# Cross-attention, ternary feed-forward network and gated recurrent layer over 16 batches

A Trainium2 kernel in raw Bass, and a series of changes to it. Each change is traced through the code, then its result is given.

The kernel runs as software-pipelined phases over 16 batches: normalisation with query and key projection (`turn_p`), softmax attention (`turn_a`), a quantised feed-forward block (`turn_b`) and a gated recurrence with output (`turn_cd`). `pipeline` gives every engine the same sequence of turns, in which a stage works on the batch that entered that many turns earlier, first as peeled turns, then as a `Fori` loop, then as a tail. Queries and keys are split into three bf16 parts, stored to DRAM, and reloaded by `load_stacks` as 96 contraction rows of `qst` and `kst`; row 96 of `qst` carries the negated maximum. Engines are ordered only by counting semaphores: a producer adds 1 per step, or 16 per DMA, and `done` waits for the count that frees a buffer or PSUM bank. The eight banks of `PS` are shared out by phase and step.

## The inputs

The reference program's inputs, by name, type and shape:

~~~text
x: float32 [16, 128, 256]
ctx_1024: float32 [16, 128, 256]
L0_xattn_Wq: float32 [256, 256]
L0_xattn_Wk: float32 [256, 256]
L0_xattn_Wv: float32 [256, 256]
L0_xattn_Wo: float32 [256, 256]
L0_ffn_ln1_g: float32 [256]
L0_ffn_ln1_b: float32 [256]
L0_ffn_w1: float32 [1024, 256]
L0_ffn_b1: float32 [1024]
L0_ffn_ln2_g: float32 [1024]
L0_ffn_ln2_b: float32 [1024]
L0_ffn_w2: float32 [256, 1024]
L0_ffn_b2: float32 [256]
L1_xattn_ifgate_w: float32 [16, 768]
L1_xattn_ifgate_b: float32 [16]
L1_xattn_outnorm_w: float32 [256]
L1_ffn_weight: float32 [256, 256]
L1_ffn_gate_w: float32 [8, 256]
L1_ffn_lora_U: float32 [8, 16, 256]
L1_ffn_lora_V: float32 [8, 256, 16]
~~~

## The kernel

This version passes the check below. Parts that the changes do not touch are left out, as marked.

~~~python
from contextlib import ExitStack
import concourse.bass as bass
from concourse import mybir
F32 = mybir.dt.float32
BF16 = mybir.dt.bfloat16
ALU = mybir.AluOpType
ACT = mybir.ActivationFunctionType
AX_X = mybir.AxisListType.X
NB, S, D = 16, 128, 256
KC = D // 128
H0, DH0 = 16, 16
H1, DH1 = 8, 32
F = 1024
FC = F // 128
E, R = 8, 16
ER = E * R
NM = D + ER + E
EPS = 1e-5
MAGIC = 12582912.0
PARTS = 3
STACK = 6 * DH0
LOADED = 7 * 16
STORED = 2 * 16
GP = 2
NG = NB // GP
class Turn:
    def __init__(self, b, slot, used):
        self.b, self.slot, self.used = b, slot, used
def peeled(t, n, unroll, stages):
    return [Turn(b, b % unroll, b // unroll) if 0 <= b < n else None for b in range(t, t - stages, -1)]
def pipeline(eng, n, unroll, stages, turn, head=4, first=0, tail=True):
    for t in range(first, head):
        turn(*peeled(t, n, unroll, stages))
    with eng.Fori(head // unroll, n // unroll, 1) as j:
        for u in range(unroll):
            turn(*[Turn(j * unroll + u - s, (u - s) % unroll, j + (u - s) // unroll) for s in range(stages)])
    if tail:
        for t in range(n, n + stages - 1):
            turn(*peeled(t, n, unroll, stages))
def done(eng, sem, at, count, per=1, extra=0):
    if isinstance(at.b, int) and per * (at.b + count) + extra <= 0:
        return
    eng.wait_ge(sem, (at.b + count) * per + extra)
class Chain:
    def __init__(self, eng, sem, per):
        self.eng, self.sem, self.per = eng, sem, per
    def start(self, at):
        self.base, self.n = at.b * self.per, 0
    def mark(self, ins):
        self.n += 1
        ins.then_inc(self.sem, 1)
        return self.base + self.n
    def link(self, ins):
        self.eng.wait_ge(self.sem, self.mark(ins))
    def end(self):
        assert self.n == self.per, (self.n, self.per)
def build(nc, A):
    ctx = ExitStack()
    with ctx:
        def sb(name, shape, dt=F32):
            return ctx.enter_context(nc.sbuf_tensor(name, shape, dt))
        def sem(name):
            return ctx.enter_context(nc.semaphore(name))
        scr_q = nc.dram_tensor("scr_q", [NG, PARTS, GP, 128, KC * S], BF16, kind="Internal").ap()
        scr_k = nc.dram_tensor("scr_k", [NG, PARTS, GP, 128, KC * S], BF16, kind="Internal").ap()
        X = sb("X", [128, NB, D])
        CTXT = sb("CTXT", [128, KC, NB * S])
        QT = sb("QT", [128, KC, NB * S])
# ... lines 69 to 102 left out
        negm = sb("negm", [128, H0], BF16)
        negmT = [sb(f"negmT{i}", [H0, S], BF16) for i in range(2)]
        yT = sb("yT", [128, 512]); rl = sb("rl", [128, H0])
        yb = sb("yb", [128, D]); yT2 = sb("yT2", [128, KC, S])
        PS = ctx.enter_context(nc.psum_tensor("PS", [128, 8, 512], F32))
        s_wqk = sem("qk_weights_loaded"); s_w = sem("other_weights_loaded")
        s_wvo = sem("vo_weights_loaded"); s_w12 = [sem(f"ffn_weights_loaded{i}") for i in range(2)]
        s_const = sem("constants_ready"); s_cc = sem("constants_chain")
        s_wq = sem("ternary_chain")
        s_wsum = sem("weight_sums_ready"); s_wtot = sem("weight_totals_ready")
        s_tern = sem("ternary_ready")
        p_x = [sem(f"p_x_loaded{i}") for i in range(4)]
        p_st = sem("p_stats_chain"); p_ve = sem("p_variance_ready"); p_rs = sem("p_rstd_ready")
# ... lines 116 to 128 left out
        x_v = A["x"].rearrange("b t d -> t b d")
        def chunks(w):
            return w.rearrange("(c p) n -> p c n", p=128)
        hb = 2 * [pT[:, 2 * i:2 * i + 2, :].rearrange("p a n -> p (a n)") for i in range(2)]
# ... lines 133 to 147 left out
        PRET = w1f[:].rearrange("p c n -> p (c n)")[0:2 * H1, :]
# ... lines 149 to 151 left out
        b_nm = sem("b_mean_ready"); b_sq = sem("b_squares_ready"); b_w2 = sem("b_variance2_ready")
        b_r2 = sem("b_rstd2_ready"); b_nb = sem("b_shift2_ready"); b_n2 = sem("b_normed_ready")
        b_g2 = sem("b_gained_ready"); b_h2 = sem("b_normed2_ready"); b_xb = sem("b_residual_biased")
        b_c3 = sem("b_absmax_chain"); b_s3 = sem("b_scale2_ready")
        b_u2 = sem("b_levels2_ready"); b_t8 = sem("b_levels2_transposed"); b_h2T = sem("b_h2T_ready")
        b_m2 = sem("b_down_done"); b_c4 = sem("b_out_chain"); b_w3 = sem("b_variance3_ready")
        b_r3 = sem("b_rstd3_ready"); b_n3 = sem("b_n3_ready"); b_t3 = sem("b_n3_transposed")
        b_QT = sem("b_QT_ready"); b_pre = sem("b_gates_projected"); b_PRE = sem("b_gates_ready")
        b_x = sem("b_x_updated"); b_c2 = sem("b_levels_chain")
        Ig = sb("Ig", [128, NB, H1]); spg = sb("spg", [128, NB, H1])
        eg = sb("eg", [128, NB, H1]); ug = sb("ug", [128, NB, H1])
        dg = sb("dg", [128, NB, H1]); th = sb("th", [128, NB, 2 * H1])
        preg = sb("preg", [128, NB, 2 * H1])
# ... lines 165 to 167 left out
        APARTS = sb("APARTS", [128, 4, S], BF16); MPARTS = sb("MPARTS", [128, 4, S], BF16)
# ... lines 169 to 202 left out
        def _(sp):
            def load_group(g):
                if g >= 4:
                    sp.wait_ge(p_ln, g - 3)
                    sp.wait_ge(p_k, g - 3)
                rows_g, cols_g = slice(g * GP, (g + 1) * GP), slice(g * GP * S, (g + 1) * GP * S)
                sp.dma_start(X[:, rows_g, :], x_v[:, rows_g, :]).then_inc(p_x[g % 4], 16)
                sp.dma_start(CTXT[:, :, cols_g], ctxT_v[:, :, cols_g]).then_inc(p_x[g % 4], 16)
            def load_weights(part):
                if part == 0:
                    sp.dma_start(w1f[:], chunks(A["w1T"])).then_inc(s_w12[0], 16)
                elif part == 1:
                    sp.dma_start(w2f[:], chunks(A["w2T"])).then_inc(s_w12[1], 16)
                elif part == 2:
                    sp.dma_start(rows[:], A["rows"].partition_broadcast(128)).then_inc(s_w, 16)
                else:
                    sp.dma_start(wg[:], chunks(A["wg"])).then_inc(s_w, 16)
                    sp.dma_start(wd[:], chunks(A["wd"])).then_inc(s_w, 16)
                    sp.dma_start(wlv[:], A["loraV"]).then_inc(s_w, 16)
            def store_parts(g):
                sp.wait_ge(p_low, g + 1)
                sp.wait_ge(p_parts, g + 1)
                for buf, scr in ((qpart, scr_q), (kpart, scr_k)):
                    sp.dma_start(scr[g].rearrange("n j p x -> p (n j) x"),
                                 buf[g % 2][:].rearrange("p n j x -> p (n j) x")).then_inc(p_stored[g % 2], 16)
            def load_stacks(at):
                done(sp, a_s2, at, -3, 4)
                done(sp, a_vm, at, -3)
                s = a_ld[at.slot]
                if isinstance(at.b, int):
                    g = at.b // GP
                    sp.wait_ge(p_stored[g % 2], (g // 2 + 1) * STORED)
                q, k = qst[at.slot], kst[at.slot]
                qd, kd = [scr[at.used * 2 + at.slot // 2, :, at.slot % 2].rearrange("n (i h) x -> n i (h x)", i=DH0)
                          for scr in (scr_q, scr_k)]
                for dst, src in ((q[0:48], qd[0:1].to_broadcast([3, DH0, H0 * S])), (k[0:48], kd),
                                 (q[48:80], qd[1:2].to_broadcast([2, DH0, H0 * S])), (k[48:80], kd[0:2]),
                                 (q[80:96], qd[2]), (k[80:96], kd[0])):
                    sp.dma_start(dst.rearrange("p h t -> p (h t)"), src).then_inc(s, 16)
                sp.dma_start(cTb[at.slot][:], ctxT_v[:, :, bass.ds(at.b * S, S)]).then_inc(s, 16)
            load_group(0)
            sp.dma_start(wqk[:], chunks(A["wqk"])).then_inc(s_wqk, 16)
            for g in range(1, 4):
                load_group(g)
            for g in range(NG):
                if g + 4 < NG:
                    load_group(g + 4)
                if g == NG - 5:
                    sp.dma_start(wvo[:], chunks(A["wvo"])).then_inc(s_wvo, 16)
                store_parts(g)
                if NG - 5 <= g < NG - 1:
                    load_stacks(Turn(g - NG + 5, g - NG + 5, 0))
            def turn_a(f, _b, _c):
                if f and not (isinstance(f.b, int) and f.b < 4):
                    if not isinstance(f.b, int) and f.slot == 0:
                        for i in range(2):
                            sp.wait_ge(p_stored[i], NG // 2 * STORED)
                    load_stacks(f)
                if f and isinstance(f.b, int) and 2 <= f.b < 6:
                    load_weights(f.b - 2)
            pipeline(sp, NB, 4, 3, turn_a, head=8)
            sp.wait_ge(c_z, 1)
            def load_c(at):
                done(sp, c_s, at, -1, 2)
                done(sp, c_pv, at, -1)
                s = c_ld[at.slot % 2]
                for h in range(4):
                    sp.dma_start(kBD[at.slot % 2][32 * h:32 * h + 32, h],
                                 ctxT_v[32 * h:32 * h + 32, :, bass.ds(at.b * S, S)]).then_inc(s, 16)
                sp.dma_start(vx2[at.slot % 2][:, :, 0:DH1],
                             A["ctx"][at.b].rearrange("t (h e) -> t h e", h=H1)).then_inc(s, 16)
            def store_out(at):
                sp.wait_ge(d_o, at.b + 1)
                sp.dma_start(A["out"][at.b], outb[at.slot % 2]).then_inc(d_st[at.slot % 2], 16)
            def turn_cd(a, _b, _c, _d, stored):
                if a:
                    load_c(a)
                if stored:
                    store_out(stored)
# ... lines 282 to 285 left out
        def _(pool):
            n = [0]
            def step(ins):
                n[0] += 1
                ins.then_inc(s_cc, 1)
                pool.wait_ge(s_cc, n[0])
            gp = nc.gpsimd
            step(gp.memset(mhalf[:], -0.5))
# ... lines 294 to 296 left out
            gp.memset(junk[:, 0:2], 0.0).then_inc(s_const, 1)
            pool.wait_ge(s_const, 1)
            def turn_p(f, _ln, _b):
                if f:
                    pool.wait_ge(p_ve, f.b + 1)
                    done(pool, p_ln, f, -1)
                    gp.tensor_tensor(rs[f.slot % 2][:], ve[f.slot % 2][:], mhalf[:, 0:GP], ALU.pow).then_inc(p_rs, 1)
# ... lines 304 to 312 left out
            gp.memset(junk[:, 0:2], 0.0).then_inc(s_const, 1)
            pool.wait_ge(s_const, 2)
            step(gp.affine_select(out=upper[:], in_=onesf[:], compare_op=ALU.is_ge, fill=0.0, base=0,
                                  pattern=[[1, 128]], channel_multiplier=-1))
# ... lines 317 to 331 left out
            def turn_b(n, a, b, p, c, d, e, f):
                if c:
                    pool.wait_ge(b_u1, c.b + 1)
                    gp.tensor_tensor(X[:, c.b, :], X[:, c.b, :], b2r, ALU.add).then_inc(b_xb, 1)
                if p:
                    pool.wait_ge(b_n2, p.b + 1)
                    gp.tensor_tensor(n2[p.slot], n2[p.slot], ln2g, ALU.mult).then_inc(b_g2, 1)
                    pool.wait_ge(b_g2, p.b + 1)
                    gp.tensor_tensor(n2[p.slot], n2[p.slot], ln2b, ALU.add).then_inc(b_h2, 1)
                if b:
                    z = sm2[b.slot]
                    pool.wait_ge(b_w2, b.b + 1)
                    gp.tensor_tensor(z[:, 3:4], z[:, 2:3], mhalf[:, 0:1], ALU.pow).then_inc(b_r2, 1)
                    pool.wait_ge(b_r2, b.b + 1)
                    gp.tensor_tensor(z[:, 4:5], z[:, 0:1], z[:, 3:4], ALU.mult).then_inc(b_nb, 1)
                if n:
                    pool.wait_ge(b_w1, n.b + 1)
                    gp.tensor_tensor(sm1[n.slot][:, 3:4], sm1[n.slot][:, 2:3], mhalf[:, 0:1], ALU.pow).then_inc(b_r1, 1)
                if d:
                    pool.wait_ge(b_w3, d.b + 1)
                    gp.tensor_tensor(sm4[d.slot][:, 3:4], sm4[d.slot][:, 2:3], mhalf[:, 0:1], ALU.pow).then_inc(b_r3, 1)
            for i in range(2):
                turn_b(*peeled(i, NB, 4, 8))
            pool.wait_ge(s_w, 16 * 4)
            pool.wait_ge(a_x, NB)
            pipeline(pool, NB, 4, 8, turn_b, head=8, first=2)
            def turn_cd(a, b, c, d):
                if c:
                    pool.wait_ge(d_w, c.b + 1)
                    gp.tensor_tensor(smd[:, 3:4], smd[:, 2:3], mhalf[:, 0:1], ALU.pow).then_inc(d_r, 1)
                if b:
                    pool.wait_ge(c_y, b.b + 1)
                    done(pool, c_x, b, 0)
                    gp.tensor_tensor(hd[:].rearrange("p (h e) -> p h e", h=H1), yc[:, :, 0:DH1],
                                     gain.rearrange("p (h e) -> p h e", h=H1), ALU.mult).then_inc(c_yg, 1)
                    pool.wait_ge(c_ms, b.b + 1)
                    gp.tensor_tensor(rr[:], ms[:], mhalf[:], ALU.pow).then_inc(c_rr, 1)
            pipeline(pool, NB, 4, 4, turn_cd)
        @block.vector
        def _(dve):
            v = nc.vector
            def take_wait(i=0):
                v.memset(spare[:, i:i + 1], 0.0)
            c1 = Chain(dve, p_st, 2)
            def turn_p(f, a, b, c):
                def parts(at, n):
                    bank, buf = ((4, kpart), (2, qpart))[n]
                    return (PS[:, bank + at.slot % 2, :].rearrange("p (c j t) -> p j c t", c=KC, j=GP),
                            [buf[at.slot % 2][:, i].rearrange("p j (c t) -> p j c t", c=KC) for i in range(PARTS)],
                            rest[n][:].rearrange("p (j c t) -> p j c t", j=GP, c=KC))
                def part_low(n):
                    _product, flat, r4 = parts(c, n)
                    dve.wait_ge(p_mid, c.b * 2 + n + 1)
                    return v.tensor_tensor(flat[2], r4, flat[1], ALU.subtract)
                def part_rest(n):
                    product, flat, r4 = parts(b, n)
                    dve.wait_ge(p_hi, b.b * 2 + n + 1)
                    v.tensor_tensor(r4, product, flat[0], ALU.subtract).then_inc(p_rest, 1)
                if a:
                    dve.wait_ge(p_rs, a.b + 1)
# ... lines 392 to 419 left out
            def wlink(ins):
                k[0] += 1
                ins.then_inc(s_wq, 1)
                dve.wait_ge(s_wq, k[0])
            def weight_means():
                dve.wait_ge(s_wtot, 1)
                wlink(v.tensor_scalar(wmean[:], PS[:, 7, 0:2], 1.0 / (D * F), 1e-5, ALU.mult, ALU.max))
                wlink(v.reciprocal(wscale[:], wmean[:]))
            def ternary_step(step):
                i = step // 3
                w, q = [t[:].rearrange("p c n -> p (c n)") for t in ((w1f, w1q), (w2f, w2q))[i]]
                if step % 3 == 0:
                    wlink(v.tensor_scalar(w, w, wscale[:, i:i + 1], MAGIC, ALU.mult, ALU.add))
                elif step % 3 == 1:
                    wlink(v.tensor_scalar(w, w, MAGIC, -1.0, ALU.subtract, ALU.max))
                else:
                    v.tensor_scalar(q, w, 1.0, None, ALU.min).then_inc(s_tern, 1)
            def sum_weights():
                dve.wait_ge(s_w, 16 * 4)
                wlink(v.tensor_scalar(gain, gain, 1.0, None, ALU.add))
                wlink(v.tensor_tensor(wg[:, KC:2 * KC, :], wg[:, KC:2 * KC, :], wg[:, 2 * KC:3 * KC, :], ALU.add))
            def turn_a(f, b, c):
                def take_max(hg):
                    dve.wait_ge(a_s1, f.b * 4 + hg + 1)
                    if hg == 0:
                        done(dve, a_nt, f, 0)
                    v.tensor_reduce(negm[:, 4 * hg:4 * hg + 4], PS[:, 2 + hg % 2, :].rearrange("p (h k) -> p h k", h=4),
                                    AX_X, ALU.max, negate=True).then_inc(a_mx, 1)
                if c:
                    y4 = PS[:, 6, :].rearrange("p (h e) -> p h e", h=H0)
                    dve.wait_ge(a_t4, c.b + 1)
                    v.reciprocal(rl[:], y4[:, :, DH0]).then_inc(a_rl, 1)
                    dve.wait_ge(a_rl, c.b + 1)
                    done(dve, a_t2, c, 0)
                    v.tensor_tensor(yb[:].rearrange("p (h e) -> p h e", h=H0), y4[:, :, 0:DH0],
                                    rl[:].unsqueeze(2).to_broadcast([128, H0, DH0]), ALU.mult).then_inc(a_y, 1)
                    if isinstance(c.b, int) and c.b == 3:
                        weight_means()
                if f:
                    take_max(0)
                    take_max(1)
                    take_max(2)
                    take_max(3)
                    dve.wait_ge(a_nt, f.b + 1)
                    if not (isinstance(f.b, int) and f.b < 2):
                        dve.wait_ge(a_row[f.slot % 2], (f.used * 2 + f.slot // 2) * 16)
                    v.tensor_copy(negmT[f.slot % 2][:], PS[0:H0, 6, 0:64].bitcast(BF16)).then_inc(a_n, 1)
                if c and isinstance(c.b, int) and 3 <= c.b < 6:
                    ternary_step(c.b - 3)
                if c and isinstance(c.b, int) and c.b == NB - 2:
                    for step in range(3, 6):
                        ternary_step(step)
                    sum_weights()
                if c:
                    dve.wait_ge(a_o, c.b + 1)
                    v.tensor_tensor(X[:, c.b, :], PS[:, 7, 256:512], X[:, c.b, :], ALU.add).then_inc(a_x, 1)
            pipeline(dve, NB, 4, 3, turn_a, head=8, tail=False)
            dve.wait_ge(s_w, 16 * 4)
# ... lines 478 to 481 left out
            def turn_b(n, a, b, _p, c, d, e, f):
                if b:
# ... lines 484 to 486 left out
                    v.scalar_tensor_tensor(out=hb[b.slot], in0=PS[:, 0:2, :].rearrange("p a n -> p (a n)"),
                                           scalar=sm1[b.slot][:, 7:8], in1=b1r, op0=ALU.mult, op1=ALU.add).then_inc(b_hb, 1)
                if a:
                    q2.start(a)
                    za = sm1[a.slot]
                    dve.wait_ge(b_r1, a.b + 1)
                    dve.wait_ge(b_c1, a.b * 3 + 3)
                    a_h1 = q2.mark(v.scalar_tensor_tensor(out=h1[:], in0=t1[:], scalar=za[:, 3:4], in1=ln1b,
                                                          op0=ALU.mult, op1=ALU.add))
                    dve.wait_ge(b_c2, a_h1)
                    a_max = q2.mark(v.tensor_reduce(za[:, 4:5], h1[:], AX_X, ALU.max, apply_absolute_value=True))
                if n:
                    q1.start(n)
                    zn = sm1[n.slot]
                    n_bn = q1.mark(v.bn_stats(zn[:, 8:14], X[:, n.b, :]))
                if a:
                    dve.wait_ge(b_c2, a_max)
                    a_unit = q2.mark(v.tensor_scalar(za[:, 5:6], za[:, 4:5], 1e-5, 1.0 / 127.0, ALU.max, ALU.mult))
                if e:
                    dve.wait_ge(b_r3, e.b + 1)
                    done(dve, b_t3, e, 0)
                    v.tensor_scalar(n3[:], X[:, e.b, :], sm4[e.slot][:, 0:1], sm4[e.slot][:, 3:4],
                                    ALU.subtract, ALU.mult).then_inc(b_n3, 1)
                if b:
                    dve.wait_ge(b_gl, b.b + 1)
                    v.tensor_scalar(zb[:, 0:1], gsum[b.slot][:], -1.0 / F, None, ALU.mult).then_inc(b_nm, 1)
                if a:
                    dve.wait_ge(b_c2, a_unit)
                    a_scale = q2.mark(v.reciprocal(za[:, 6:7], za[:, 5:6]))
                    v.tensor_scalar(za[:, 7:8], za[:, 5:6], wmean[:, 0:1], None, ALU.mult)
                    dve.wait_ge(b_c2, a_scale)
                    done(dve, b_t1, a, 0)
                    v.tensor_scalar(u1[:], h1[:], za[:, 6:7], MAGIC, ALU.mult, ALU.add).then_inc(b_u1, 1)
                    q2.end()
                if c:
                    q3.start(c)
                    zc = sm3[c.slot]
                    dve.wait_ge(b_h2, c.b + 1)
                    c_max = q3.mark(v.tensor_reduce(zc[:, 0:1], n2[c.slot], AX_X, ALU.max, apply_absolute_value=True))
# ... lines 526 to 529 left out
                if b:
                    dve.wait_ge(b_sq, b.b + 1)
                    v.tensor_scalar(zb[:, 2:3], gssq[b.slot][:], 1.0 / F, EPS, ALU.mult, ALU.add).then_inc(b_w2, 1)
                if c:
                    dve.wait_ge(b_c3, c_max)
                    c_unit = q3.mark(v.tensor_scalar(zc[:, 1:2], zc[:, 0:1], 1e-5, 1.0 / 127.0, ALU.max, ALU.mult))
                    dve.wait_ge(b_c3, c_unit)
                    v.reciprocal(zc[:, 3:4], zc[:, 1:2]).then_inc(b_s3, 1)
                    v.tensor_scalar(zc[:, 4:5], zc[:, 1:2], wmean[:, 1:2], None, ALU.mult)
                    q3.end()
                if n:
                    dve.wait_ge(b_c1, n_var)
                    v.tensor_scalar(zn[:, 2:3], zn[:, 1:2], 1.0 + EPS, EPS * EPS, ALU.mult, ALU.add).then_inc(b_w1, 1)
                if f:
                    dve.wait_ge(b_pre, f.b + 1)
                    v.tensor_copy(PRET[:, bass.ds(f.b * S, S)], PS[0:2 * H1, 3, 0:S]).then_inc(b_PRE, 1)
                if d:
# ... lines 547 to 550 left out
                    v.scalar_tensor_tensor(out=X[:, d.b, :], in0=PS[:, 2, 0:256], scalar=sm3[d.slot][:, 4:5], in1=X[:, d.b, :],
                                           op0=ALU.mult, op1=ALU.add).then_inc(b_x, 1)
                    dve.wait_ge(b_x, d.b + 1)
                    take_wait(1)
# ... lines 555 to 558 left out
                if n:
                    q1.mark(v.scalar_tensor_tensor(out=t1[:], in0=X[:, n.b, :], scalar=zn[:, 0:1], in1=ln1g,
                                                   op0=ALU.subtract, op1=ALU.mult))
                    q1.end()
                if d:
                    dve.wait_ge(b_c4, d_var)
                    v.tensor_scalar(zd[:, 2:3], zd[:, 1:2], EPS, None, ALU.add).then_inc(b_w3, 1)
                    q4.end()
            for i in range(2):
                turn_a(*peeled(NB + i, NB, 4, 3))
                turn_b(*peeled(i, NB, 4, 8))
            dve.wait_ge(a_x, NB)
            pipeline(dve, NB, 4, 8, turn_b, head=8, first=2)
            gn = [0]
            def link(ins):
                gn[0] += 1
                ins.then_inc(g, 1)
                dve.wait_ge(g, gn[0])
            dve.wait_ge(g_tp, 1)
            v.tensor_tensor(preg[:], PS[:, 0, 0:256].rearrange("p (b n) -> p b n", b=NB),
                            gbias.unsqueeze(1).to_broadcast([128, NB, 2 * H1]), ALU.add).then_inc(g_pre, 1)
            dve.wait_ge(g_th, 1)
            v.tensor_scalar(Ig[:], th[:, :, 0:H1], 15.0, None, ALU.mult)
            invu = preg[:, :, 0:H1]
            dve.wait_ge(g_act, 1)
            link(v.tensor_scalar(ug[:], eg[:], 1.0, None, ALU.add))
            v.tensor_scalar(dg[:], ug[:], -1.0, None, ALU.add).then_inc(g_e, 1)
            link(v.reciprocal(invu, ug[:]))
            dve.wait_ge(g_e, 1)
            link(v.tensor_tensor(dg[:], eg[:], dg[:], ALU.subtract))
            link(v.tensor_tensor(dg[:], dg[:], invu, ALU.mult))
            dve.wait_ge(g_act, 2)
            v.tensor_tensor(spg[:], spg[:], dg[:], ALU.add).then_inc(g_pre, 1)
            dve.wait_ge(g_pe, 1)
            (pa, ra), (pm, rm) = [(part[n], resg[:, n, :]) for n in range(2)]
            link(v.tensor_copy(aT[:], PS[:, 1, 0:128]))
            v.tensor_copy(pa[:, 0, :], aT[:]).then_inc(g_a, 1)
            link(v.tensor_tensor_scan(MT[:], aT[:], aT[:], -3.0e38, ALU.max, ALU.max))
            v.tensor_scalar(nMT[:], MT[:], -1.0, None, ALU.mult).then_inc(g_m, 1)
            dve.wait_ge(g_a, 1)
            v.tensor_tensor(ra, aT[:], pa[:, 0, :], ALU.subtract).then_inc(g_a, 1)
            dve.wait_ge(g_m, 1)
            v.tensor_copy(pm[:, 0, :], nMT[:]).then_inc(g_m, 1)
# ... lines 602 to 621 left out
            def turn_cd(a, b, c, d):
                def weights(n):
                    dve.wait_ge(c_d, a.b * 2 + n + 1)
                    dve.wait_ge(c_s, a.b * 2 + n + 1)
                    if n == 0:
                        done(dve, c_pv, a, 0)
                    v.scalar_tensor_tensor(out=smT[n], in0=PS[:, 2 + n, :], scalar=SC1, in1=dT[n],
                                           op0=ALU.mult, op1=ALU.mult).then_inc(c_sm, 1)
# ... lines 630 to 685 left out
                if b:
# ... lines 687 to 698 left out
                    dve.wait_ge(c_ch, b_twice)
                    v.tensor_scalar(ms[:], den[:, :, 3], 1.0 / DH1, 1e-6, ALU.mult, ALU.add).then_inc(c_ms, 1)
                    cc.end()
            pipeline(dve, NB, 4, 4, turn_cd)
        @block.scalar
        def _(act):
            s = nc.scalar
            def turn_p(_st, f, b):
                def high(n, ready, bank, buf):
                    act.wait_ge(ready, b.b + 1)
                    flat = [buf[b.slot % 2][:, i].rearrange("p j (c t) -> p j c t", c=KC) for i in range(2)]
                    s.activation(flat[0], PS[:, bank + b.slot % 2, :].rearrange("p (c j t) -> p j c t", c=KC, j=GP),
                                 ACT.Copy).then_inc(p_hi, 1)
                    return flat[1]
                def middle(n, mid):
                    act.wait_ge(p_rest, b.b * 2 + n + 1)
                    s.activation(mid, rest[n][:].rearrange("p (j c t) -> p j c t", j=GP, c=KC), ACT.Copy).then_inc(p_mid, 1)
                if b:
                    if not (isinstance(b.b, int) and b.b < 2):
                        act.wait_ge(p_stored[b.slot % 2], (b.used * 2 + b.slot // 2) * STORED)
                    mid_k = high(0, p_k, 4, kpart)
                if f:
                    act.wait_ge(p_tr, f.b + 1)
                    done(act, p_q, f, -1)
                    s.activation(lnT[f.slot % 2][:].rearrange("p c t -> p (c t)"), PS[:, f.slot % 2, :], ACT.Copy).then_inc(p_lnT, 1)
                if b:
                    mid_q = high(1, p_q, 2, qpart)
                    middle(0, mid_k)
                    middle(1, mid_q)
            pipeline(act, NG, 4, 3, turn_p)
            def weight_sum(i):
                act.wait_ge(s_w12[i], 16)
                w, q = ((w1f, w1q), (w2f, w2q))[i]
                s.activation(q[:].rearrange("p c n -> p (c n)"), w[:].rearrange("p c n -> p (c n)"), ACT.Abs,
                             accum_out=wabs[:, i:i + 1]).then_inc(s_wsum, 1)
            act.wait_ge(s_const, 2)
            def turn_a(f, b, c):
                def exp(hg):
                    act.wait_ge(a_s2, b.b * 4 + hg + 1)
                    done(act, a_pv, b, -1, 4, hg + 1)
                    s.activation(pT[:, hg, :], PS[:, hg % 2, :], ACT.Exp, scale=float(DH0) ** -0.5).then_inc(a_e, 1)
                if b:
                    exp(0)
                    exp(1)
                    exp(2)
                if c:
                    act.wait_ge(a_t2, c.b + 1)
                    done(act, a_o, c, 0)
                    s.activation(yT2[:].rearrange("p c t -> p (c t)"), PS[:, 7, 0:256], ACT.Copy).then_inc(a_yT2, 1)
                if b:
                    exp(3)
                    act.wait_ge(a_pv, b.b * 4 + 4)
                    done(act, a_t4, b, 0)
                    s.activation(yT[:], PS[:, 5, :], ACT.Copy).then_inc(a_yT, 1)
                if f:
                    act.wait_ge(a_vm, f.b + 1)
                    done(act, a_pv, f, -1, 4)
                    s.activation(vx[f.slot % 2][:, :, 0:DH0], PS[:, 4, 0:256].rearrange("p (h e) -> p h e", h=H0),
                                 ACT.Copy).then_inc(a_v, 1)
                    act.wait_ge(a_n, f.b + 1)
                    act.dma_start(qst[f.slot][STACK:STACK + 1], negmT[f.slot % 2][:]).then_inc(a_row[f.slot % 2], 16)
                    if isinstance(f.b, int) and f.b in (3, 4):
                        weight_sum(f.b - 3)
            pipeline(act, NB, 4, 3, turn_a, head=8, tail=False)
            def turn_b(_n, a, b, _p, c, d, e, f):
                if b:
                    act.wait_ge(b_hb, b.b + 1)
                    done(act, b_n2, b, -1)
                    s.activation(gl[b.slot], hb[b.slot], ACT.Gelu, accum_out=gsum[b.slot][:]).then_inc(b_gl, 1)
                if d:
                    act.wait_ge(b_t8, d.b + 1)
                    done(act, b_m2, d, 0)
                    s.activation(h2T[:].rearrange("p c t -> p (c t)"), PS[:, 5:7, :].rearrange("p a n -> p (a n)"),
                                 ACT.Copy, bias=-MAGIC).then_inc(b_h2T, 1)
                if b:
                    act.wait_ge(b_nm, b.b + 1)
                    done(act, b_w2, b, -1)
                    s.activation(junk[:], gl[b.slot], ACT.Square, bias=sm2[b.slot][:, 0:1],
                                 accum_out=gssq[b.slot][:]).then_inc(b_sq, 1)
                if e:
                    act.wait_ge(b_t3, e.b + 1)
                    s.activation(QT[:, :, bass.ds(e.b * S, S)], PS[:, 7, 0:256].rearrange("p (c t) -> p c t", c=KC),
                                 ACT.Copy).then_inc(b_QT, 1)
                if a:
                    act.wait_ge(b_t1, a.b + 1)
                    done(act, b_m1, a, 0)
                    s.activation(hT[:].rearrange("p c t -> p (c t)"), PS[:, 4, 0:256], ACT.Copy, bias=-MAGIC).then_inc(b_hT, 1)
                if c:
                    act.wait_ge(b_s3, c.b + 1)
                    done(act, b_t8, c, 0)
                    s.activation(u2, n2[c.slot], ACT.Copy, scale=sm3[c.slot][:, 3:4], bias=MAGIC).then_inc(b_u2, 1)
                if b:
                    act.wait_ge(b_nb, b.b + 1)
                    done(act, b_u2, b, -1)
                    s.activation(n2[b.slot], gl[b.slot], ACT.Identity, scale=sm2[b.slot][:, 3:4],
                                 bias=sm2[b.slot][:, 4:5]).then_inc(b_n2, 1)
            for i in range(2):
                turn_a(*peeled(NB + i, NB, 4, 3))
                turn_b(*peeled(i, NB, 4, 8))
            pipeline(act, NB, 4, 8, turn_b, head=8, first=2)
            act.wait_ge(g_pre, 1)
            s.activation(th[:], preg[:], ACT.Tanh, scale=1.0 / 15.0).then_inc(g_th, 1)
            act.wait_ge(g_th, 1)
            s.activation(eg[:], th[:, :, H1:2 * H1], ACT.Exp, scale=-15.0).then_inc(g_act, 1)
            act.wait_ge(g, 1)
            s.activation(spg[:], ug[:], ACT.Ln).then_inc(g_act, 1)
            act.wait_ge(g_sel, 1)
            s.activation(APARTS[:], PS[:, 4, :].rearrange("p (g s) -> p g s", g=4), ACT.Copy).then_inc(g_AP, 1)
            act.wait_ge(g_pre, 3)
            s.activation(EM[:].rearrange("p b h -> p (b h)"), Mt[:], ACT.Exp, scale=-1.0).then_inc(g_act, 1)
            def turn_cd(a, b, c, d):
                def exp(n):
                    act.wait_ge(c_arg, a.b * 2 + n + 1)
                    done(act, c_sm, a, -1, 2, n + 1)
                    s.activation(dT[n], PS[:, n, :], ACT.Exp).then_inc(c_d, 1)
                if d:
                    act.wait_ge(d_mx, d.b + 1)
                    s.activation(eD[:], PS[:, 7, D + ER:NM], ACT.Exp, bias=ngm[:], accum_out=esum[:]).then_inc(d_e, 1)
                if b:
                    act.wait_ge(c_pv, b.b + 1)
# ... lines 819 to 838 left out
        def _(pe):
# ... lines 840 to 843 left out
                def project(w, rhs, bank, s_out):
                    for oc in range(KC):
                        for kc in range(KC):
                            last = t.matmul(PS[:, bank + b.slot % 2, oc * 256:(oc + 1) * 256],
                                            w[:, kc, oc * 128:(oc + 1) * 128], rhs(kc), start=(kc == 0), stop=(kc == KC - 1))
                    last.then_inc(s_out, 1)
# ... lines 850 to 866 left out
            pe.wait_ge(s_const, 2)
            pe.wait_ge(s_wvo, 16)
            def turn_a(f, b, c):
                def shifted(hg):
                    done(pe, a_e, b, 0, 4, hg - 1)
                    for j in range(4):
                        h = 4 * hg + j
                        last = t.matmul(PS[:, hg % 2, j * 128:(j + 1) * 128], kst[b.slot][0:STACK + 1, h, :],
                                        qst[b.slot][0:STACK + 1, h, :], start=True, stop=True)
                    last.then_inc(a_s2, 1)
                def for_max(hg):
                    done(pe, a_mx, f, 0, 4, hg - 1)
                    for j in range(4):
                        h = 4 * hg + j
                        last = t.matmul(PS[:, 2 + hg % 2, j * 128:(j + 1) * 128], qst[f.slot][0:STACK, h, :],
                                        kst[f.slot][0:STACK, h, :], start=True, stop=True)
                    last.then_inc(a_s1, 1)
                def pv(hg):
                    pe.wait_ge(a_e, b.b * 4 + hg + 1)
                    if hg == 0:
                        pe.wait_ge(a_v, b.b + 1)
                        done(pe, a_yT, b, 0)
                    for j in range(4):
                        h = 4 * hg + j
                        last = t.matmul(PS[32 * j:32 * j + 32, 5, hg * 128:(hg + 1) * 128], vx[b.slot % 2][:, h, :],
                                        pT[:, hg, j * 128:(j + 1) * 128], start=True, stop=True)
                    last.then_inc(a_pv, 1)
                if c:
                    pe.wait_ge(a_yT, c.b + 1)
                    done(pe, a_n, c, 2) if f else pe.wait_ge(a_n, NB)
                    for i in range(4):
                        last = t.transpose(PS[:, 6, i * 128:(i + 1) * 128], yT[:, i * 128:(i + 1) * 128], identf[:])
                    last.then_inc(a_t4, 1)
                if f:
                    pe.wait_ge(a_ld[f.slot], LOADED * (f.used + 1))
                    for_max(0)
                    for_max(1)
                    done(pe, a_v, f, 0)
                    for kc in range(KC):
                        last = t.matmul(PS[:, 4, 0:256], cTb[f.slot][:, kc, :], wv[:, kc, :],
                                        start=(kc == 0), stop=(kc == KC - 1))
                    last.then_inc(a_vm, 1)
                if b:
                    pe.wait_ge(a_row[b.slot % 2], 16 * (b.used * 2 + b.slot // 2 + 1))
                    shifted(0)
                    shifted(1)
                if c:
                    pe.wait_ge(a_y, c.b + 1)
# ... lines 915 to 934 left out
                if f:
                    pe.wait_ge(a_mx, f.b * 4 + 4)
                    done(pe, a_y, f, -1)
                    t.transpose(PS[0:H0, 6, 0:64].bitcast(BF16), negm[:], identb[:]).then_inc(a_nt, 1)
                if b:
                    pv(3)
                if c:
                    pe.wait_ge(a_yT2, c.b + 1)
                    for kc in range(KC):
                        last = t.matmul(PS[:, 7, 256:512], yT2[:, kc, :], wo[:, kc, :],
                                        start=(kc == 0), stop=(kc == KC - 1))
                    last.then_inc(a_o, 1)
            pipeline(pe, NB, 4, 3, turn_a, head=8, tail=False)
            def turn_b(_n, a, b, _p, c, d, e, f):
                if e:
                    pe.wait_ge(b_n3, e.b + 1)
                    done(pe, b_QT, e, 0)
                    for i in range(KC):
                        last = t.transpose(PS[:, 7, i * 128:(i + 1) * 128], n3[:, i * 128:(i + 1) * 128], identf[:])
                    last.then_inc(b_t3, 1)
                if d:
                    if isinstance(d.b, int) and d.b == 0:
                        pe.wait_ge(s_tern, 2)
                        pe.wait_ge(s_wq, 8)
                    pe.wait_ge(b_h2T, d.b + 1)
                    done(pe, b_x, d, 0)
                    for i in range(FC):
                        last = t.matmul(PS[:, 2, 0:256], h2T[:, i, :], w2q[:, i, :], start=(i == 0), stop=(i == FC - 1))
                    last.then_inc(b_m2, 1)
                if a:
                    if isinstance(a.b, int) and a.b == 0:
                        pe.wait_ge(a_v, NB)
                        pe.wait_ge(a_e, 4 * NB)
                        pe.wait_ge(s_tern, 1)
                    pe.wait_ge(b_u1, a.b + 1)
                    done(pe, b_hT, a, 0)
                    for i in range(KC):
                        last = t.transpose(PS[:, 4, i * 128:(i + 1) * 128], u1[:, i * 128:(i + 1) * 128], identf[:])
                    last.then_inc(b_t1, 1)
                    pe.wait_ge(b_hT, a.b + 1)
                    done(pe, b_hb, a, 0)
                    for n in range(2):
                        for kc in range(KC):
                            last = t.matmul(PS[:, n, :], hT[:, kc, :], w1q[:, kc, n * 512:(n + 1) * 512],
                                            start=(kc == 0), stop=(kc == KC - 1))
                    last.then_inc(b_m1, 1)
                if e:
                    pe.wait_ge(b_QT, e.b + 1)
                    done(pe, b_PRE, e, 0)
                    for i in range(2 * KC):
                        src = QT if i < KC else CTXT
                        last = t.matmul(PS[0:2 * H1, 3, 0:S], wg[:, i, :], src[:, i % KC, bass.ds(e.b * S, S)],
                                        start=(i == 0), stop=(i == 2 * KC - 1))
                    last.then_inc(b_pre, 1)
                if c:
                    pe.wait_ge(b_u2, c.b + 1)
                    done(pe, b_h2T, c, 0)
                    for i in range(FC):
                        last = t.transpose(PS[:, 5 + i // 4, (i % 4) * 128:(i % 4 + 1) * 128],
                                           u2[:, i * 128:(i + 1) * 128], identf[:])
                    last.then_inc(b_t8, 1)
# ... lines 996 to 1033 left out
                def scores(n):
                    if n == 0:
                        pe.wait_ge(c_ld[a.slot % 2], 80 * (a.used * 2 + a.slot // 2 + 1))
                    done(pe, c_sm, a, 0, 2, n - 1)
                    for j in range(4):
                        last = t.matmul(PS[:, 2 + n, j * 128:(j + 1) * 128], kBD[a.slot % 2][:, j, n, :],
                                        QT[:, n, bass.ds(a.b * S, S)], start=True, stop=True)
                    last.then_inc(c_s, 1)
# ... lines 1042 to 1079 left out
def kernel(**inputs):
# ... lines 1081 to 1084 left out
    def t2(w):
        return np.ascontiguousarray(w.T)
    def by_dim(w):
        return w.reshape(D, 2, 8, DH0).transpose(0, 1, 3, 2).reshape(D, D)
# ... lines 1089 to 1103 left out
    aps = {k: nc.dram_tensor("in_" + k, v.shape, mybir.dt.from_np(v.dtype), kind="ExternalInput").ap() for k, v in arrays.items()}
    aps["out"] = nc.dram_tensor("out", [NB, S, D], F32, kind="ExternalOutput").ap()
# ... lines 1106 to 1108 left out
~~~

## The check

Each version is built for the chip and then run in the instruction-level simulator with its race detector on. The run must end, and the outputs must be finite and agree with the reference within bounds. A version can fail by a data race (a PSUM bank conflict among them), a semaphore race, a deadlock, NaN or inf, wrong values, a read of memory that it has not written, or a refusal by the build. The simulator fills memory that was never written with NaN and refuses most reads of bytes that still belong to an earlier tile.

## Change 1, to the kernel above

~~~diff
--- before.py
+++ after.py
@@ -106,7 +106,7 @@
         yb = sb("yb", [128, D]); yT2 = sb("yT2", [128, KC, S])
         PS = ctx.enter_context(nc.psum_tensor("PS", [128, 8, 512], F32))
         s_wqk = sem("qk_weights_loaded"); s_w = sem("other_weights_loaded")
-        s_wvo = sem("vo_weights_loaded"); s_w12 = [sem(f"ffn_weights_loaded{i}") for i in range(2)]
+        s_wvo = sem("vo_weights_loaded"); s_w12 = sem("ffn_weights_loaded")
         s_const = sem("constants_ready"); s_cc = sem("constants_chain")
         s_wq = sem("ternary_chain")
         s_wsum = sem("weight_sums_ready"); s_wtot = sem("weight_totals_ready")
@@ -210,9 +210,9 @@
                 sp.dma_start(CTXT[:, :, cols_g], ctxT_v[:, :, cols_g]).then_inc(p_x[g % 4], 16)
             def load_weights(part):
                 if part == 0:
-                    sp.dma_start(w1f[:], chunks(A["w1T"])).then_inc(s_w12[0], 16)
+                    sp.dma_start(w1f[:], chunks(A["w1T"])).then_inc(s_w12, 16)
                 elif part == 1:
-                    sp.dma_start(w2f[:], chunks(A["w2T"])).then_inc(s_w12[1], 16)
+                    sp.dma_start(w2f[:], chunks(A["w2T"])).then_inc(s_w12, 16)
                 elif part == 2:
                     sp.dma_start(rows[:], A["rows"].partition_broadcast(128)).then_inc(s_w, 16)
                 else:
@@ -252,12 +252,17 @@
                 store_parts(g)
                 if NG - 5 <= g < NG - 1:
                     load_stacks(Turn(g - NG + 5, g - NG + 5, 0))
-            def turn_a(f, _b, _c):
+            def write_shift_row(at):
+                sp.wait_ge(a_n, at.b + 1)
+                sp.dma_start(qst[at.slot][STACK:STACK + 1], negmT[at.slot % 2][:]).then_inc(a_row[at.slot % 2], 16)
+            def turn_a(f, _b, c):
                 if f and not (isinstance(f.b, int) and f.b < 4):
                     if not isinstance(f.b, int) and f.slot == 0:
                         for i in range(2):
                             sp.wait_ge(p_stored[i], NG // 2 * STORED)
                     load_stacks(f)
+                if c:
+                    write_shift_row(c)
                 if f and isinstance(f.b, int) and 2 <= f.b < 6:
                     load_weights(f.b - 2)
             pipeline(sp, NB, 4, 3, turn_a, head=8)
@@ -727,7 +732,7 @@
                     middle(1, mid_q)
             pipeline(act, NG, 4, 3, turn_p)
             def weight_sum(i):
-                act.wait_ge(s_w12[i], 16)
+                act.wait_ge(s_w12, 16 * (i + 1))
                 w, q = ((w1f, w1q), (w2f, w2q))[i]
                 s.activation(q[:].rearrange("p c n -> p (c n)"), w[:].rearrange("p c n -> p (c n)"), ACT.Abs,
                              accum_out=wabs[:, i:i + 1]).then_inc(s_wsum, 1)
@@ -755,8 +760,6 @@
                     done(act, a_pv, f, -1, 4)
                     s.activation(vx[f.slot % 2][:, :, 0:DH0], PS[:, 4, 0:256].rearrange("p (h e) -> p h e", h=H0),
                                  ACT.Copy).then_inc(a_v, 1)
-                    act.wait_ge(a_n, f.b + 1)
-                    act.dma_start(qst[f.slot][STACK:STACK + 1], negmT[f.slot % 2][:]).then_inc(a_row[f.slot % 2], 16)
                     if isinstance(f.b, int) and f.b in (3, 4):
                         weight_sum(f.b - 3)
             pipeline(act, NB, 4, 3, turn_a, head=8, tail=False)
~~~

This change merges the two `s_w12` semaphores into one with waits at 16 and 32, and moves the `negmT` row DMA from the scalar queue to `write_shift_row`, run at stage `c` of the sync queue's `turn_a`. Two things are to be checked: whether `s_w12` at 16 guarantees that `w1f` has fully landed, and whether each `a_row` increment comes without a cycle among `load_stacks`, `a_n` and `a_s2`.

`load_weights(0)` is issued in sync turn 2 and `load_weights(1)` in turn 3, so both can be in flight, and a count of 16 alone does not prove `w1f`. `weight_sum(0)` stands in scalar turn 3, after `exp(0)` of batch 2 has waited for `a_s2` at 9. That count follows the tensor engine's wait for `a_row[0]` at 32, and row 2 is issued in sync turn 4, behind both loads. All three DMAs use 16 engines: 128 partitions, or 16 heads. The Trainium skill's DMA page states that a semaphore increment lands after every earlier write of its engine. Both weights have landed, and `s_w12` is 32, before either wait.

In sync turn t, `load_stacks(t)` needs `a_s2` at 4(t-3), whose last row, t-4, went out in turn t-2. `write_shift_row` then needs `a_n` at t-1, made in tensor and vector turn t-2, which need only rows t-3 and t-4. Every wait points to an earlier sync turn. The tail issues rows 14 and 15, so each batch adds 16.

Verdict: it passes the check.

Result: the version passed the check.

## Change 2, to the kernel above

~~~diff
--- before.py
+++ after.py
@@ -29,14 +29,8 @@
 def peeled(t, n, unroll, stages):
     return [Turn(b, b % unroll, b // unroll) if 0 <= b < n else None for b in range(t, t - stages, -1)]
 def pipeline(eng, n, unroll, stages, turn, head=4, first=0, tail=True):
-    for t in range(first, head):
+    for t in range(first, n + stages - 1 if tail else n):
         turn(*peeled(t, n, unroll, stages))
-    with eng.Fori(head // unroll, n // unroll, 1) as j:
-        for u in range(unroll):
-            turn(*[Turn(j * unroll + u - s, (u - s) % unroll, j + (u - s) // unroll) for s in range(stages)])
-    if tail:
-        for t in range(n, n + stages - 1):
-            turn(*peeled(t, n, unroll, stages))
 def done(eng, sem, at, count, per=1, extra=0):
     if isinstance(at.b, int) and per * (at.b + count) + extra <= 0:
         return
@@ -155,7 +149,7 @@
         b_c3 = sem("b_absmax_chain"); b_s3 = sem("b_scale2_ready")
         b_u2 = sem("b_levels2_ready"); b_t8 = sem("b_levels2_transposed"); b_h2T = sem("b_h2T_ready")
         b_m2 = sem("b_down_done"); b_c4 = sem("b_out_chain"); b_w3 = sem("b_variance3_ready")
-        b_r3 = sem("b_rstd3_ready"); b_n3 = sem("b_n3_ready"); b_t3 = sem("b_n3_transposed")
+        b_r3 = sem("b_rstd3_ready"); b_p3 = sem("b_power3_ready"); b_n3 = sem("b_n3_ready"); b_t3 = sem("b_n3_transposed")
         b_QT = sem("b_QT_ready"); b_pre = sem("b_gates_projected"); b_PRE = sem("b_gates_ready")
         b_x = sem("b_x_updated"); b_c2 = sem("b_levels_chain")
         Ig = sb("Ig", [128, NB, H1]); spg = sb("spg", [128, NB, H1])
@@ -233,11 +227,11 @@
                     g = at.b // GP
                     sp.wait_ge(p_stored[g % 2], (g // 2 + 1) * STORED)
                 q, k = qst[at.slot], kst[at.slot]
-                qd, kd = [scr[at.used * 2 + at.slot // 2, :, at.slot % 2].rearrange("n (i h) x -> n i (h x)", i=DH0)
+                qd, kd = [scr[at.used * 2 + at.slot // 2, :, at.slot % 2].rearrange("n (i h) x -> i n (h x)", i=DH0)
                           for scr in (scr_q, scr_k)]
-                for dst, src in ((q[0:48], qd[0:1].to_broadcast([3, DH0, H0 * S])), (k[0:48], kd),
-                                 (q[48:80], qd[1:2].to_broadcast([2, DH0, H0 * S])), (k[48:80], kd[0:2]),
-                                 (q[80:96], qd[2]), (k[80:96], kd[0])):
+                for dst, src in ((q[0:48], qd[:, 0:1].to_broadcast([DH0, 3, H0 * S])), (k[0:48], kd),
+                                 (q[48:80], qd[:, 1:2].to_broadcast([DH0, 2, H0 * S])), (k[48:80], kd[:, 0:2]),
+                                 (q[80:96], qd[:, 2]), (k[80:96], kd[:, 0])):
                     sp.dma_start(dst.rearrange("p h t -> p (h t)"), src).then_inc(s, 16)
                 sp.dma_start(cTb[at.slot][:], ctxT_v[:, :, bass.ds(at.b * S, S)]).then_inc(s, 16)
             load_group(0)
@@ -349,7 +343,9 @@
                     gp.tensor_tensor(sm1[n.slot][:, 3:4], sm1[n.slot][:, 2:3], mhalf[:, 0:1], ALU.pow).then_inc(b_r1, 1)
                 if d:
                     pool.wait_ge(b_w3, d.b + 1)
-                    gp.tensor_tensor(sm4[d.slot][:, 3:4], sm4[d.slot][:, 2:3], mhalf[:, 0:1], ALU.pow).then_inc(b_r3, 1)
+                    gp.tensor_tensor(sm4[d.slot][:, 3:4], sm4[d.slot][:, 2:3], mhalf[:, 0:1], ALU.pow).then_inc(b_p3, 1)
+                    pool.wait_ge(b_p3, d.b + 1)
+                    gp.tensor_tensor(sm4[d.slot][:, 5:6], sm4[d.slot][:, 4:5], sm4[d.slot][:, 3:4], ALU.mult).then_inc(b_r3, 1)
             for i in range(2):
                 turn_b(*peeled(i, NB, 4, 8))
             pool.wait_ge(s_w, 16 * 4)
@@ -502,21 +498,13 @@
                 if a:
                     dve.wait_ge(b_c2, a_max)
                     a_unit = q2.mark(v.tensor_scalar(za[:, 5:6], za[:, 4:5], 1e-5, 1.0 / 127.0, ALU.max, ALU.mult))
-                if e:
-                    dve.wait_ge(b_r3, e.b + 1)
-                    done(dve, b_t3, e, 0)
-                    v.tensor_scalar(n3[:], X[:, e.b, :], sm4[e.slot][:, 0:1], sm4[e.slot][:, 3:4],
-                                    ALU.subtract, ALU.mult).then_inc(b_n3, 1)
                 if b:
                     dve.wait_ge(b_gl, b.b + 1)
                     v.tensor_scalar(zb[:, 0:1], gsum[b.slot][:], -1.0 / F, None, ALU.mult).then_inc(b_nm, 1)
                 if a:
                     dve.wait_ge(b_c2, a_unit)
-                    a_scale = q2.mark(v.reciprocal(za[:, 6:7], za[:, 5:6]))
+                    q2.mark(v.reciprocal(za[:, 6:7], za[:, 5:6]))
                     v.tensor_scalar(za[:, 7:8], za[:, 5:6], wmean[:, 0:1], None, ALU.mult)
-                    dve.wait_ge(b_c2, a_scale)
-                    done(dve, b_t1, a, 0)
-                    v.tensor_scalar(u1[:], h1[:], za[:, 6:7], MAGIC, ALU.mult, ALU.add).then_inc(b_u1, 1)
                     q2.end()
                 if c:
                     q3.start(c)
@@ -562,6 +550,7 @@
                     q1.end()
                 if d:
                     dve.wait_ge(b_c4, d_var)
+                    v.tensor_scalar(zd[:, 4:5], zd[:, 0:1], -1.0, None, ALU.mult)
                     v.tensor_scalar(zd[:, 2:3], zd[:, 1:2], EPS, None, ALU.add).then_inc(b_w3, 1)
                     q4.end()
             for i in range(2):
@@ -761,6 +750,11 @@
                         weight_sum(f.b - 3)
             pipeline(act, NB, 4, 3, turn_a, head=8, tail=False)
             def turn_b(_n, a, b, _p, c, d, e, f):
+                if e:
+                    act.wait_ge(b_r3, e.b + 1)
+                    done(act, b_t3, e, 0)
+                    s.activation(n3[:], X[:, e.b, :], ACT.Identity, scale=sm4[e.slot][:, 3:4],
+                                 bias=sm4[e.slot][:, 5:6]).then_inc(b_n3, 1)
                 if b:
                     act.wait_ge(b_hb, b.b + 1)
                     done(act, b_n2, b, -1)
@@ -775,6 +769,10 @@
                     done(act, b_w2, b, -1)
                     s.activation(junk[:], gl[b.slot], ACT.Square, bias=sm2[b.slot][:, 0:1],
                                  accum_out=gssq[b.slot][:]).then_inc(b_sq, 1)
+                if a:
+                    act.wait_ge(b_c2, a.b * 4 + 4)
+                    done(act, b_t1, a, 0)
+                    s.activation(u1[:], h1[:], ACT.Copy, scale=sm1[a.slot][:, 6:7], bias=MAGIC).then_inc(b_u1, 1)
                 if e:
                     act.wait_ge(b_t3, e.b + 1)
                     s.activation(QT[:, :, bass.ds(e.b * S, S)], PS[:, 7, 0:256].rearrange("p (c t) -> p c t", c=KC),
~~~

This change unrolls `pipeline` fully, reorders the rows that `load_stacks` writes, and moves the `n3` and `u1` computations to the scalar engine, with a shift that Pool computes in `sm4`. Two things are to be checked: whether `h1` stays unmodified until the `u1` activation has read it, and whether each row of `qst` still meets its matching part in `kst`.

The `q2` chain still marks four instructions per batch: `h1`, its maximum, the unit and the reciprocal. The scalar engine waits for `b_c2` at `a.b * 4 + 4`, so `h1` and the scale in `sm1[a.slot][:, 6:7]` are complete before it reads. The next `h1` write comes one vector turn later, behind that turn's `hb` instruction for the previous batch, in a queue that the Trainium skill's PSUM page calls strict FIFO. `hb` reads banks 0 and 1, whose matmuls the tensor engine issues only after `b_u1` at `a.b + 1`. The kernel above passes the check, so that read is already ordered behind those matmuls. `b_u1` now rises when the activation completes, so `h1` has been read before it is rewritten.

Rows 0 to 47 now hold part 0 of query element i in `qst` row 3i+n and part n of key element i in `kst` row 3i+n. Rows 48 to 79 pair part 1 with key parts 0 and 1 at 48+2i+n, and rows 80 to 95 pair part 2 with part 0. Both operands use one order, so each product keeps its partner in the contraction.

Verdict: it passes the check.

Result: the version passed the check.

## Change 3, on top of change 2

~~~diff
--- before.py
+++ after.py
@@ -29,8 +29,14 @@
 def peeled(t, n, unroll, stages):
     return [Turn(b, b % unroll, b // unroll) if 0 <= b < n else None for b in range(t, t - stages, -1)]
 def pipeline(eng, n, unroll, stages, turn, head=4, first=0, tail=True):
-    for t in range(first, n + stages - 1 if tail else n):
+    for t in range(first, head):
         turn(*peeled(t, n, unroll, stages))
+    with eng.Fori(head // unroll, n // unroll, 1) as j:
+        for u in range(unroll):
+            turn(*[Turn(j * unroll + u - s, (u - s) % unroll, j + (u - s) // unroll) for s in range(stages)])
+    if tail:
+        for t in range(n, n + stages - 1):
+            turn(*peeled(t, n, unroll, stages))
 def done(eng, sem, at, count, per=1, extra=0):
     if isinstance(at.b, int) and per * (at.b + count) + extra <= 0:
         return
@@ -487,6 +493,7 @@
                     za = sm1[a.slot]
                     dve.wait_ge(b_r1, a.b + 1)
                     dve.wait_ge(b_c1, a.b * 3 + 3)
+                    done(dve, b_u1, a, 0)
                     a_h1 = q2.mark(v.scalar_tensor_tensor(out=h1[:], in0=t1[:], scalar=za[:, 3:4], in1=ln1b,
                                                           op0=ALU.mult, op1=ALU.add))
                     dve.wait_ge(b_c2, a_h1)
~~~

This change restores the `Fori` loop in `pipeline` and makes the vector engine wait on `b_u1` before it writes `h1`. Two things are to be checked: whether the new `b_u1` wait is always met by scalar-engine work that does not itself wait for that `h1`, and whether the waits and slots of the moved `n3` and `u1` steps stay right with loop-valued `Turn` fields.

In vector turn t, `a.b` is t-1, so `done(dve, b_u1, a, 0)` asks for `b_u1` at t-1, the activation of batch t-2; for batch 0 it returns without waiting. The scalar engine issues that activation in turn t-1. It needs `b_c2` at 4(t-1), the marks of vector turn t-1, and `b_t1` at t-2. Ahead of it, scalar turn t-1 waits for `b_hb` and `b_nm` of batch t-3 from vector turn t-1, `b_t8` of batch t-6 from tensor turn t-2, and `b_r3` of batch t-7 from Pool turn t-2. None of these needs vector turn t, so the wait is always met.

The loop covers turns 8 to 15 with j of 2 and 3, and peeled turns cover the others up to 22. Stage `e` gets batch 4j+u-6 and slot `(u - s) % unroll` with s of 6, which is that batch modulo 4, the slot Pool used for it as stage `d`. Stage `a` gets batch 4j+u-1 in the same way. The thresholds `e.b + 1` and `a.b * 4 + 4` take the loop value, so they equal those of the unrolled turns.

Verdict: it passes the check.

Result: the version passed the check.

## Change 4, on top of change 1

~~~diff
--- before.py
+++ after.py
@@ -904,11 +904,6 @@
                     pe.wait_ge(a_ld[f.slot], LOADED * (f.used + 1))
                     for_max(0)
                     for_max(1)
-                    done(pe, a_v, f, 0)
-                    for kc in range(KC):
-                        last = t.matmul(PS[:, 4, 0:256], cTb[f.slot][:, kc, :], wv[:, kc, :],
-                                        start=(kc == 0), stop=(kc == KC - 1))
-                    last.then_inc(a_vm, 1)
                 if b:
                     pe.wait_ge(a_row[b.slot % 2], 16 * (b.used * 2 + b.slot // 2 + 1))
                     shifted(0)
@@ -941,6 +936,12 @@
                     t.transpose(PS[0:H0, 6, 0:64].bitcast(BF16), negm[:], identb[:]).then_inc(a_nt, 1)
                 if b:
                     pv(3)
+                if f:
+                    done(pe, a_v, f, 0)
+                    for kc in range(KC):
+                        last = t.matmul(PS[:, 4, 0:256], cTb[f.slot][:, kc, :], wv[:, kc, :],
+                                        start=(kc == 0), stop=(kc == KC - 1))
+                    last.then_inc(a_vm, 1)
                 if c:
                     pe.wait_ge(a_yT2, c.b + 1)
                     for kc in range(KC):
~~~

This change moves the `cTb` by `wv` projection, with its `a_v` wait and `a_vm` increment, from after `for_max(1)` to after `pv(3)` in the tensor engine's `turn_a`. Two things are to be checked: whether `pv(3)` can always finish without work that waits on that turn's `a_vm`, and whether `cTb[f.slot]` and PSUM bank 4 are held for the projection until its new position.

In tensor turn t, `pv(3)` waits for `a_e` at 4(t-1)+4, which `exp(3)` of batch t-1 raises. The scalar engine issues `exp(3)` before the `if f:` block that waits for `a_vm` at t+1. `pv(0)` needs `a_v` at t, raised in scalar turn t-1 from the projection of tensor turn t-1. The sync queue waits for `a_vm` only in `load_stacks`, which in sync turn t+1, ahead of row t-1, asks for it at t-2, the projection of turn t-3, beside a wait for `a_s2` of batch t-3 that comes from tensor turn t-2. Nothing that `pv(3)` needs waits for this turn's `a_vm`.

`cTb[f.slot]` is among the seven loads counted by `a_ld`, awaited before `for_max(0)`. The next load into that slot is batch f+4, which asks for `a_vm` at f+1, so it follows the projection wherever that stands in the turn. In bank 4, `done(pe, a_v, f, 0)` moves along with the matmuls: the copy of batch f-1 is complete before they write. The other matmuls printed in `turn_a` use banks 0 to 3, 5, 6 and 7. The scalar copy still waits for `a_vm`, and the first bank 4 write of `turn_b` waits for `a_v` at 16.

Verdict: it passes the check.

Result: the version passed the check.

## Change 5, on top of change 2

~~~diff
--- before.py
+++ after.py
@@ -487,6 +487,7 @@
                     za = sm1[a.slot]
                     dve.wait_ge(b_r1, a.b + 1)
                     dve.wait_ge(b_c1, a.b * 3 + 3)
+                    done(dve, b_u1, a, 0)
                     a_h1 = q2.mark(v.scalar_tensor_tensor(out=h1[:], in0=t1[:], scalar=za[:, 3:4], in1=ln1b,
                                                           op0=ALU.mult, op1=ALU.add))
                     dve.wait_ge(b_c2, a_h1)
@@ -550,7 +551,6 @@
                     q1.end()
                 if d:
                     dve.wait_ge(b_c4, d_var)
-                    v.tensor_scalar(zd[:, 4:5], zd[:, 0:1], -1.0, None, ALU.mult)
                     v.tensor_scalar(zd[:, 2:3], zd[:, 1:2], EPS, None, ALU.add).then_inc(b_w3, 1)
                     q4.end()
             for i in range(2):
~~~

This change makes the vector engine wait on `b_u1` before it writes `h1`, and removes the instruction that writes the negated `zd[:, 0:1]` to `zd[:, 4:5]`. Two things are to be checked: whether the new `b_u1` wait can always be met in the engines' program orders, and whether `sm4[d.slot][:, 4:5]` holds the negated mean when Pool multiplies it into `sm4[d.slot][:, 5:6]`.

In vector turn t, `a.b` is t-1, so the added wait asks for `b_u1` at t-1, the activation of batch t-2 in scalar turn t-1. That activation needs `b_c2` at 4(t-1), the marks of vector turn t-1, and the scalar steps before it need `b_hb` and `b_nm` from that same vector turn. None needs vector turn t, and batch 0 skips the wait, so it can always be met.

Pool's `d` step waits for `b_w3`, raises `sm4[d.slot][:, 2:3]` to the power into column 3, then multiplies `sm4[d.slot][:, 4:5]` by column 3 into column 5. The vector engine's `b_w3` instruction writes column 2. The instruction that put the negated column 0 into column 4 is the one removed, while Pool's read of column 4 stays.

With `d.b` of 0, in Pool turn 5, the multiply reads column 4 of `sm4[0]`, which no printed line fills any more. The check refuses a read of memory that was not written. On a chip, leftover bytes times column 3 would become the `bias` of the `n3` activation.

Verdict: it reads memory that it has not written, or goes out of bounds.

Result: the version read memory that it had not written, or went out of bounds.

~~~text
RuntimeError: Attempt to read data for sbuf tensor sm4_0 (id: 79) accessed memory that's uninitialized
~~~
